# A change to a kernel

A Trainium2 kernel in raw Bass. Each change is traced through the code before it is run; then its result is given, and at the end why.

## The kernel

This version passes the check below. Parts that the changes do not touch are left out, as marked.

~~~python
import math
from contextlib import ExitStack
import numpy as np
import concourse.bass as bass
from concourse import mybir
F32 = mybir.dt.float32
BF16 = mybir.dt.bfloat16
I32 = mybir.dt.int32
U32 = mybir.dt.uint32
U8 = mybir.dt.uint8
ALU = mybir.AluOpType
ACT = mybir.ActivationFunctionType
AX = mybir.AxisListType
P = 128
NB = 4
NT = 4
NTOK = NB * NT * P
CK = 77
NE = 8
FF = 512
NC = FF // P
# ... lines 22 to 38 left out
        self.sem = ctx.enter_context(nc.semaphore(name))
# ... lines 40 to 42 left out
    def plan(self, phase, per, reps=1):
        self.base[phase] = (self.total, per)
        self.total += per * reps
    def after(self, phase, j=0, b=0):
        base, per = self.base[phase]
        return b * per + (base + j + 1)
# ... lines 49 to 51 left out
        self.full = Event(nc, ctx, name + "_full")
        self.drained = Event(nc, ctx, name + "_drained", credit=1)
    def plan(self, phase, per, reps=1):
        self.full.plan(phase, per, reps)
        self.drained.plan(phase, per, reps)
    def wait_empty(self, pe, phase, j=0, b=0):
        pe.wait_ge(self.drained.sem, self.drained.after(phase, j - 1, b))
    def wait_full(self, eng, phase, j=0, b=0):
        eng.wait_ge(self.full.sem, self.full.after(phase, j, b))
    def wait_drained(self, eng, phase, j=0, b=0):
        eng.wait_ge(self.drained.sem, self.drained.after(phase, j, b))
# ... lines 63 to 68 left out
def four_layers(nc, a, out):
    ctx = ExitStack()
    with ctx:
        def sb(name, shape, dt=F32):
            return ctx.enter_context(nc.sbuf_tensor(name, shape, dt))
        def event(name, credit=0):
            return Event(nc, ctx, name, credit)
        S = [Bank(nc, ctx, f"scores{i}") for i in range(3)]
        TB = [Bank(nc, ctx, f"probsT{i}") for i in range(2)]
        O = Bank(nc, ctx, "mixed")
        X = Bank(nc, ctx, "transposed")
        Y = Bank(nc, ctx, "result")
        BANKS = S + TB + [O, X, Y]
        x = sb("x", [P, NB * NT, P])
        xn = sb("xn", [P, NT, P])
        z = sb("z", [P, NT, P])
        xnT = sb("xnT", [P, NT * P])
        stats = sb("stats", [P, NT, 6])
        mv = sb("mv", [P, NT, 2])
        ve = sb("ve", [P, NT])
        rstd = sb("rstd", [P, NT])
        stats_z = sb("stats_z", [P, NT, 6])
        mv_z = sb("mv_z", [P, NT, 2])
        ve_z = sb("ve_z", [P, NT])
        rstd_z = sb("rstd_z", [P, NT])
        minus_half = sb("minus_half", [P, NT])
        eps5 = sb("eps5", [P, NT])
        eps12 = sb("eps12", [P, NT])
# ... lines 97 to 102 left out
        hT = sb("hT", [P, NC, 512])
        ident = sb("ident", [P, P])
# ... lines 105 to 114 left out
        GB = sb("GB", [P, NB, H16, CK])
# ... lines 116 to 165 left out
        wgc = sb("wgc", [P, NE + 2])
        cols3 = sb("cols3", [P, 2 + NC])
# ... lines 168 to 177 left out
        gbf = GB[:, :, :, :].rearrange("p b h k -> p (b h k)")
# ... lines 179 to 195 left out
        loaded = {}
        for n in ("x", "const", "w0", "ctx", "mask1", "mask3", "ffn0", "attn1", "ffn1", "attn2", "ffn2", "attn3", "small3", "ffn3"):
            loaded[n] = event("loaded_" + n)
# ... lines 199 to 206 left out
        passed = event("passed")
        pool_passed = event("pool_passed")
        mv_ready = event("mv_ready")
# ... lines 210 to 215 stand in the diff
        den_ready = event("den_ready")
        scaled_ready = event("scaled_ready")
        square_ready = [event(f"square_ready{c}") for c in range(NC)]
# ... lines 219 to 221 left out
        x_done = event("x_done")
# ... lines 223 to 230 left out
        base_added = event("base_added")
# ... lines 232 to 243 left out
        def load(eng, group, dst, src, **kw):
            loads[group] += 16
            eng.dma_start(dst, src, **kw).then_inc(loaded[group].sem, 16)
        ATT = {
# ... lines 248 to 253 left out
        def plan_norm(L):
            for e in (stats_ready, mv_ready, ve_ready, rstd_ready):
                e.plan(L, 2 if L in ("L2f", "L3f") else 1, NB)
            xn_ready.plan(L, 1, NB)
            if L in ("L2f", "L3f"):
                z_ready.plan(L, 1, NB)
        def plan_attention(L):
            c = ATT[L]
            plan_norm(L)
            if c["H"] == 2:
# ... lines 264 to 268 left out
                x_done.plan(L, 1, NB)
# ... lines 270 to 274 left out
            max_ready.plan(L, 3 if c["bias"] else 1, NB * NT)
            exp_ready.plan(L, NT, NB)
            den_ready.plan(L, 2 if c["fold"] else 1, NB * NT)
            if c["fold"]:
# ... lines 279 to 285 stand in the diff
            return None if i == 0 else LAYERS[i - 1]
        INNER = {"L2f", "L3f"}
        def ln_stats_dve(dve, L, b, j=0, stats=stats, mv=mv):
            if j == 0:
                p = prev_of(L, b)
                if p is None:
                    dve.wait_ge(loaded["x"].sem, 16)
                else:
                    dve.wait_ge(x_done.sem, x_done.after(p, 0, b))
            else:
                dve.wait_ge(xn_ready.sem, xn_ready.after(L, 0, b))
            for t in range(NT):
                last = dve.bn_stats(stats[:, t, :], x[:, b * NT + t, :] if j == 0 else xn[:, t, :])
            last.then_inc(stats_ready.sem, 1)
            dve.wait_ge(stats_ready.sem, stats_ready.after(L, j, b))
            dve.sem_inc(passed.sem, 1)
            for t in range(NT):
                last = dve.bn_aggr(mv[:, t, :], stats[:, t, :])
            last.then_inc(mv_ready.sem, 1)
        def ln_rstd_pool(pool, L, b, j=0, mv=mv, ve=ve, rstd=rstd):
            eps = eps12 if (L == "L3f" and j == 1) else eps5
            pool.wait_ge(mv_ready.sem, mv_ready.after(L, j, b))
            pool.tensor_tensor(ve[:, :], mv[:, :, 1], eps[:, :], ALU.add).then_inc(ve_ready.sem, 1)
            pool.wait_ge(ve_ready.sem, ve_ready.after(L, j, b))
            pool.tensor_tensor(rstd[:, :], ve[:, :], minus_half[:, :], ALU.pow).then_inc(rstd_ready.sem, 1)
        def ln_apply_dve(dve, L, b, j=0, mv=mv, rstd=rstd):
            dve.wait_ge(rstd_ready.sem, rstd_ready.after(L, j, b))
            if j == 0:
                wait_xn_free(dve, L, b)
            src = (lambda t: x[:, b * NT + t, :]) if j == 0 else (lambda t: xn[:, t, :])
            dst, ev = (xn, xn_ready) if j == 0 else (z, z_ready)
            for t in range(NT):
                last = dve.tensor_scalar(dst[:, t, :], src(t), mv[:, t, 0:1], rstd[:, t:t + 1],
                                         ALU.subtract, ALU.mult)
            last.then_inc(ev.sem, 1)
        def wait_xn_free(dve, L, b):
            xt = XT_UNIT[L]
            if isinstance(b, int) and b == 0:
# ... lines 324 to 330 left out
        def front_dve(dve, L, b):
            for j in range(2 if L in INNER else 1):
                ln_stats_dve(dve, L, b, j)
                ln_apply_dve(dve, L, b, j)
        def front_pool(pool, L, b):
            for j in range(2 if L in INNER else 1):
                ln_rstd_pool(pool, L, b, j)
        def early_norm(eng, name, L):
            i = LAYERS.index(L) + 1
            if i == len(LAYERS) or name not in ("dve", "pool"):
# ... lines 341 to 351 stand in the diff
            for t in range(NT):
                last = pe.transpose(X.t[:, t * P:(t + 1) * P], xn[:, t, :], ident[:, :])
            last.then_inc(X.full.sem, 1)
        def front_act(act, L, b, free=None):
            X.wait_full(act, L, XT_UNIT[L], b)
            if free is not None:
                free(act)
            act.activation(xnT[:, :], X.t[:, :], ACT.Copy).then_inc(X.drained.sem, 1)
        def scores_pe(pe, L, b, t, banks=(0, 1, 2)):
# ... lines 361 to 363 left out
            lhs = xnT[:, t * P:(t + 1) * P]
            for j in banks:
# ... lines 366 to 369 left out
                if c["mask"] is not None:
                    pe.matmul(o, identb[:, :], spread(c["mask"][:, b * NT + t, :], 1, h1 - h0),
                              start=True, stop=False)
                pe.matmul(o, lhs, c["G"][:, b, h0:h1, :], start=c["mask"] is None, stop=True)\
                    .then_inc(S[j].full.sem, 1)
        def shift_dve(dve, L, b, t):
# ... lines 376 to 385 left out
            if c["bias"]:
                dve.tensor_tensor(m, m, head_bias[:, :], ALU.add).then_inc(max_ready.sem, 1)
                dve.wait_ge(max_ready.sem, max_ready.after(L, k * t + 1, 0) + b * (k * NT))
                dve.tensor_tensor(m, m, head_bias[:, :], ALU.subtract).then_inc(max_ready.sem, 1)
                dve.wait_ge(max_ready.sem, max_ready.after(L, k * t + 2, 0) + b * (k * NT))
            for bk, h0, h1 in parts:
                dve.tensor_tensor(prob[:, t, h0 * CK:h1 * CK].rearrange("p (h k) -> p h k", k=CK),
                                  bk.t[:, 0:(h1 - h0) * CK].rearrange("p (h k) -> p h k", k=CK),
                                  spread(m[:, h0:h1], 2, CK), ALU.subtract).then_inc(bk.drained.sem, 1)
        def exp_act(act, L, b, t):
            c = ATT[L]
            S[2].wait_drained(act, L, t, b)
            act.activation(prob[:, t, :], prob[:, t, :], ACT.Exp, scale=c["scale"]).then_inc(exp_ready.sem, 1)
# ... lines 399 to 455 left out
        def probT_act(act, L, b, t, units=(0,)):
# ... lines 457 to 468 left out
        def mixed_dve(dve, L, b, t):
            c = ATT[L]
            if c["fold"]:
                bk, u = (O, Y)[t % 2], t // 2
                bk.wait_full(dve, L, u, b)
                ins = dve.tensor_tensor(x[:, b * NT + t, :], x[:, b * NT + t, :], bk.t[:, 0:P], ALU.add)
# ... lines 475 to 483 left out
                              spread(r, 2, dv), ALU.mult).then_inc(O.drained.sem, 1)
        def tail_transposes_pe(pe, L, b, done=NT - 1):
            O.wait_drained(pe, L, done, b)
# ... lines 487 to 495 stand in the diff
        def tail_project_pe(pe, L, b, unit=NT):
            c = ATT[L]
            O.wait_drained(pe, L, unit, b)
            for t in range(NT):
                last = pe.matmul(Y.t[:, t * P:(t + 1) * P], mixT[:, t * P:(t + 1) * P], c["wout"],
                                 start=c["row"] is None and t == 0, stop=t == NT - 1, skip_group_check=True)
            last.then_inc(Y.full.sem, 1)
        def tail_act(act, L, b, unit=NT):
            O.wait_full(act, L, unit, b)
            act.activation(mixT[:, :], O.t[:, :], ACT.Copy).then_inc(O.drained.sem, 1)
        def tail_dve(dve, L, b):
            if ATT[L]["fold"]:
                dve.wait_ge(Y.drained.sem, Y.drained.after(L, 1, b))
# ... lines 509 to 521 stand in the diff
                if front is not None:
                    front_pe(eng, L, front)
                if ahead is not None:
# ... lines 525 to 533 stand in the diff
                mix_pe(eng, L, b, t)
            elif name == "act":
                probT_act(eng, L, b, t, (0, 1))
                if front is not None:
# ... lines 538 to 543 stand in the diff
            elif name == "dve":
                if before is not None:
# ... lines 546 to 551 stand in the diff
                    if t < NT - 1:
                        normalise_dve(eng, L, b, t + 1)
                    elif ahead is not None:
                        normalise_dve(eng, L, b + 1, 0)
                if ahead is not None:
                    shift_dve(eng, L, *ahead)
                if stats is not None:
# ... lines 559 to 567 stand in the diff
                    elif ahead is not None:
                        normalise_pool(eng, L, b + 1, 0)
        def prepared_pe(pe, L):
            for bk in BANKS:
                if "prep" + L in bk.drained.base:
                    bk.wait_drained(pe, "prep" + L, bk.drained.base["prep" + L][1] - 1)
        def run_attention16(eng, name, L):
            fold = ATT[L]["fold"]
# ... lines 576 to 581 left out
            if fold and name in ("dve", "pool"):
                (normalise_dve if name == "dve" else normalise_pool)(eng, L, 0, 0)
            if L == "L1x" and name != "pool":
                {"pe": folded_values_pe, "act": folded_values_act, "dve": folded_values_dve}[name](eng)
            if L == "L3x" and name in ("pe", "act"):
                for part in range(5, PREP03_PARTS):
                    {"pe": prep03_pe, "act": prep03_act}[name](eng, L, part)
# ... lines 589 to 616 stand in the diff
            if i == 0:
                X.wait_drained(pe, L, 0, b)
            bk = S[i]
            bk.wait_empty(pe, L, 0, b)
            for u in range(2):
                t = 2 * i + u
                o = bk.t[:, u * 2 * CK:(u + 1) * 2 * CK]
                if t == 0:
                    pe.matmul(o, ident[:, :], spread(causal[:, :], 1, 2), start=True, stop=False)
                last = pe.matmul(o, xnT[:, t * P:(t + 1) * P], G2[:, b, :, :], start=t != 0, stop=True)
            last.then_inc(bk.full.sem, 1)
        def pair_shift_dve(dve, b, i):
# ... lines 629 to 634 left out
            dve.tensor_tensor(prob[:, i, 0:4 * CK].rearrange("p (q k) -> p q k", k=CK), v, spread(m, 2, CK),
                              ALU.subtract).then_inc(S[i].drained.sem, 1)
# ... lines 637 to 751 left out
        def prep03_pe(pe, L, part):
# ... lines 753 to 755 left out
            if part == 0:
                X.wait_empty(pe, ph_, 0)
                if first:
                    pe.wait_ge(made.sem, MADE)
                    pe.wait_ge(loaded["ctx"].sem, 16)
                    for b in range(NB):
                        last = pe.transpose(X.t[:, b * CK:(b + 1) * CK], ctx_tok[:, b, :], ident[0:CK, 0:CK])
                else:
                    pe.wait_ge(loaded["attn3"].sem, LOADS["attn3"])
# ... lines 765 to 767 left out
                if first:
                    pe.wait_ge(loaded["w0"].sem, LOADS["w0"])
                    O.wait_empty(pe, ph_, 0)
                    pe.transpose(O.t[:, 0:P], w0[:, 0, :], ident[:, :]).then_inc(O.full.sem, 1)
# ... lines 772 to 824 left out
        def prep03_dve(dve, L, part):
            ph_ = "prep" + L
            if 1 <= part <= NB:
# ... lines 828 to 832 left out
                if b == NB - 1:
                    dve.wait_ge(dve_prep.sem, dve_prep.after(ph_, NB - 1))
                    dve.sem_inc(Y.drained.sem, 1)
# ... lines 836 to 858 left out
        def prep1_pe(pe):
            L = "prepL1x"
            pe.wait_ge(loaded["attn1"].sem, LOADS["attn1"])
# ... lines 862 to 930 left out
        def prep1_dve(dve):
            L = "prepL1x"
            dve.wait_ge(loaded["mask1"].sem, LOADS["mask1"])
# ... lines 934 to 963 left out
        def prep2_pe(pe):
            L = "prepL2x"
            pe.wait_ge(loaded["attn2"].sem, LOADS["attn2"])
# ... lines 967 to 974 left out
            for h, (bk, src) in enumerate(((S[0], Y), (S[1], O))):
                src.wait_drained(pe, L)
# ... lines 977 to 1015 left out
        mean, scale, hi, lo = wsc[:, 0, 0:5], wsc[:, 0, 8:13], wsc[:, 1, 0:5], wsc[:, 1, 8:13]
        def ternary_scales_dve(dve):
            dve.wait_ge(loaded["ffn0"].sem, LOADS["ffn0"])
# ... lines 1019 to 1058 left out
        def prep_ffn0_pe(pe):
            L = "prepL0f"
            pe.wait_ge(loaded["ffn0"].sem, LOADS["ffn0"])
# ... lines 1062 to 1097 left out
        def proj_pe(pe, L, b, w, row, ready, halfway=None):
# ... lines 1099 to 1111 left out
        def x_rows(b):
            return x[:, b * NT:(b + 1) * NT, :] if isinstance(b, int) else x[:, bass.ds(b * NT, NT), :]
        def add_result_dve(dve, L, b):
# ... lines 1115 to 1118 left out
            dve.sem_inc(x_done.sem, 1)
        def run_ffn0(eng, name):
            L = "L0f"
            def squares(b, chunks):
                for c in chunks:
                    FC_BANKS[c].wait_drained(eng, L, 0, b)
                    eng.tensor_tensor(hT[:, c, :], hT[:, c, :], hT[:, c, :], ALU.mult).then_inc(square_ready[c].sem, 1)
            if name == "act":
                eng.wait_ge(zeroed.sem, 16)
            def relus(b):
                for c, bk in enumerate(FC_BANKS):
                    bk.wait_full(eng, L, 0, b)
                    eng.activation(hT[:, c, :], bk.t[:, :], ACT.Relu).then_inc(bk.drained.sem, 1)
# ... lines 1132 to 1168 left out
        WHOLE = NB * NT
# ... lines 1170 to 1172 left out
        for key, dims in (("xnT", (NB, 512)), ("weighted", (2, 4, P)), ("odd", (2, P)), ("sums", (NT, P)),
                          ("lg", (WHOLE, NE)), ("ex", (WHOLE, NE)), ("second", (WHOLE, NE)), ("top", (WHOLE, 8)),
                          ("index", (WHOLE, 8)), ("indexf", (WHOLE, 8)), ("gates", (WHOLE, NE)), ("gs", (4, WHOLE))):
# ... lines 1176 to 1201 left out
        def run_ffn1(eng, name):
# ... lines 1203 to 1210 left out
            def keep_xnT_act(b):
                X.wait_full(eng, L, 0, b)
                eng.activation(f1["xnT"][:, bass.ds(b, 1), :].squeeze(1), X.t[:, :], ACT.Copy)
                eng.activation(xnT[:, :], X.t[:, :], ACT.Copy).then_inc(X.drained.sem, 1)
            def logits_dve(b):
                O.wait_full(eng, L, 0, b)
                d = f1["lg"][:, b * NT:(b + 1) * NT, :] if isinstance(b, int) else f1["lg"][:, bass.ds(b * NT, NT), :]
                eng.tensor_tensor(d, O.t[:, 0:NT * NE].rearrange("p (t e) -> p t e", t=NT),
                                  spread(bg1[:, :], 1, NT), ALU.add).then_inc(O.drained.sem, 1)
            def gates_dve():
# ... lines 1221 to 1226 left out
                lg_, ex_, second, top, index, indexf, gs_ = (f1[i] for i in (
# ... lines 1228 to 1269 left out
            def stage_act(b, half):
                src = f1["xnT"][:, b, :] if isinstance(b, int) else f1["xnT"][:, bass.ds(b, 1), :].squeeze(1)
                c = slice(256 * half, 256 * half + 256)
                eng.activation(mixT[:, c], src[:, c], ACT.Copy).then_inc(lhs_ready.sem, 1)
            def weigh_act(b, t):
# ... lines 1275 to 1277 left out
                for e in range(4):
                    last = eng.activation(f1["weighted"][:, t % 2, e, :], bk.t[:, e * P:(e + 1) * P], ACT.Copy,
                                          scale=gsel[:, t, 4 + e:5 + e])
                last.then_inc(bk.drained.sem, 1)
            def sum_pool(b, t):
# ... lines 1283 to 1288 left out
                if t == 0:
                    eng.wait_ge(x_done.sem, x_done.after(L, 0, b - 1))
# ... lines 1291 to 1296 left out
            def weigh_dve(b, t):
# ... lines 1298 to 1303 left out
                eng.scalar_tensor_tensor(xt, part(0), g(0), xt, ALU.mult, ALU.add).then_inc(chain.sem, 1)
# ... lines 1305 to 1309 left out
                eng.scalar_tensor_tensor(odd, part(3), g(3), odd, ALU.mult, ALU.add).then_inc(bk.drained.sem, 1)
            def select_dve(b):
                src = gates1[:, b * NT:(b + 1) * NT, :] if isinstance(b, int) else gates1[:, bass.ds(b * NT, NT), :]
                eng.tensor_copy(gsel[:, :, :], src).then_inc(selected.sem, 1)
            def finish_dve(b):
                eng.wait_ge(pool_sum.sem, pool_sum.after(L, 3 * NT - 1, b))
                eng.tensor_tensor(x_rows(b), x_rows(b), f1["sums"], ALU.add).then_inc(base_added.sem, 1)
                eng.wait_ge(base_added.sem, base_added.after(L, 0, b))
# ... lines 1318 to 1375 left out
            else:
# ... lines 1377 to 1382 left out
                if name == "act":
# ... lines 1384 to 1387 left out
                    eng.activation(f1["ex"], f1["lg"], ACT.Exp).then_inc(gate_exp.sem, 1)
# ... lines 1389 to 1404 left out
        def run_ffn2(eng, name):
            L = "L2f"
            def front(b):
                if name == "pe":
                    front_pe(eng, L, b)
                    eng.wait_ge(z_ready.sem, z_ready.after(L, 0, b))
# ... lines 1411 to 1461 left out
            def last_linear(b):
# ... lines 1463 to 1472 left out
                elif name == "act":
                    Y.wait_full(eng, L, 0, b)
                    if b:
                        eng.wait_ge(x_done.sem, x_done.after(L, 0, b - 1))
                    eng.activation(gout[:, :], Y.t[:, :], ACT.Gelu).then_inc(Y.drained.sem, 1)
                elif name == "dve":
                    Y.wait_drained(eng, L, 0, b)
                    eng.tensor_tensor(x_rows(b), x_rows(b), gout[:, :].rearrange("p (t d) -> p t d", t=NT), ALU.add)\
                        .then_inc(x_done.sem, 1)
            if name == "pe":
                eng.wait_ge(loaded["ffn2"].sem, LOADS["ffn2"])
            if name == "act":
                eng.wait_ge(loaded["ffn2"].sem, LOADS["ffn2"])
            if name == "dve":
                eng.wait_ge(loaded["ffn2"].sem, LOADS["ffn2"])
            if name in ("pe", "act"):
                front(0)
            attn_linear(0)
            hidden(0, 0)
            if name in ("dve", "pool"):
                front(1)
            for b in range(NB):
                for t in range(NT - 1):
                    hidden(b, t + 1)
                    if t == 2 and b < NB - 1 and name in ("pe", "act"):
                        front(b + 1)
# ... lines 1499 to 1502 left out
                if name in ("dve", "pool") and b < NB - 2:
                    front(b + 2)
                elif b == NB - 2:
                    early_norm(eng, name, L)
                down(b, NT - 1)
                last_linear(b)
# ... lines 1509 to 1526 stand in the diff
            res_exp.plan(L, 1)
            TB[1].plan("place", 1)
            for bk in FC_BANKS + [Y]:
# ... lines 1530 to 1532 left out
                bk.plan("experts", NE // 2)
            O.plan("experts", NE // 2)
            Y.plan("experts", NE // 2)
            for bk in FC_BANKS + [Y]:
# ... lines 1537 to 1559 stand in the diff
            pool.wait_ge(z_ready.sem, z_ready.after(L, 0, b))
            pool.sem_inc(pool_passed.sem, 1)
            pool.tensor_tensor(dst, z[:, :, :], spread(nw_all, 1, NT), ALU.mult).then_inc(normed_ready.sem, 1)
            pool.wait_ge(normed_ready.sem, normed_ready.after(L, 0, b))
            pool.sem_inc(pool_passed.sem, 1)
# ... lines 1565 to 1615 stand in the diff
                            .then_inc(bk.full.sem, 1)
                    proj_pe(eng, ph, u, res_w2, 4, lambda pe, u_, c: FC_BANKS[c].wait_drained(pe, ph, 0, u_))
                elif name == "act":
                    for c, bk in enumerate(FC_BANKS):
                        bk.wait_full(eng, ph, 0, u)
                        eng.activation(hT[:, c, :], bk.t[:, :], ACT.Gelu_apprx_tanh, bias=cols3[:, 2 + c:3 + c])\
                            .then_inc(bk.drained.sem, 1)
                elif name == "dve":
                    Y.wait_full(eng, ph, 0, u)
                    for t in range(NT):
                        g = b * NT + t
                        xt = x[:, g, :]
                        ins = eng.scalar_tensor_tensor(xt, Y.t[:, t * P:(t + 1) * P],
                                                       coef0[:, g:g + 1] if isinstance(b, int)
                                                       else coef0[:, bass.ds(g, 1)], xt, ALU.mult, ALU.add)
# ... lines 1631 to 1644 left out
            elif name == "act":
                eng.wait_ge(res_step.sem, res_step.after(L, 3))
                eng.activation(f3["ex"], f3["lg"], ACT.Exp).then_inc(res_exp.sem, 1)
            elif name == "dve":
# ... lines 1649 to 1654 left out
                def step(ins):
                    nonlocal m
                    m += 1
# ... lines 1658 to 1664 stand in the diff
                for g in range(WHOLE):
                    last = eng.max(top[:, g, :], lg_[:, g, 0:NE])
                k(last)
                for g in range(WHOLE):
                    last = eng.max_index(index[:, g, :].bitcast(U32), top[:, g, :], lg_[:, g, 0:NE])
                k(last)
                k(eng.tensor_copy(expert_of, index[:, :, 0].bitcast(U32)))
                k(eng.tensor_tensor(chosen, spread(iota8[:, :], 1, WHOLE), spread(expert_of, 2, NE), ALU.is_equal))
# ... lines 1673 to 1676 left out
                step(eng.tensor_reduce(place, counted, AX.X, ALU.add))
                step(eng.tensor_scalar(kept, place, float(CAP), None, ALU.is_lt))
                step(eng.scalar_tensor_tensor(slot, expert_of, float(CAP), place, ALU.mult, ALU.add))
                step(eng.tensor_scalar(dropped, kept, -float(2 * NTOK), float(2 * NTOK), ALU.mult, ALU.add))
                step(eng.tensor_tensor(slot_put, slot, dropped, ALU.add))
                step(eng.tensor_tensor(slot_get, slot, kept, ALU.mult))
                eng.wait_ge(res_exp.sem, res_exp.after(L))
                k(eng.tensor_reduce(gs_[:, 0, :], ex_[:, :, 0:NE], AX.X, ALU.add))
# ... lines 1685 to 1703 left out
            if name != "pool":
                eng.wait_ge(loaded["ffn3"].sem, LOADS["ffn3"])
# ... lines 1706 to 1747 left out
            elif name == "dve":
                for e in range(NE):
                    bo = tile_out(e)
                    bo.wait_full(eng, "experts", e // 2)
                    eng.tensor_tensor(expert_out[:, 2 * e:2 * e + 2, :], bo.t[:, 0:256].rearrange("p (j d) -> p j d", j=2),
                                      spread(out_b_all[:, e, :], 1, 2), ALU.add).then_inc(bo.drained.sem, 1)
# ... lines 1754 to 1761 left out
            if name == "dve":
                Y.wait_drained(eng, "L3f late")
                for b in range(NB):
# ... lines 1765 to 1769 left out
                    last.then_inc(x_done.sem, 1)
        def route_constants_pool(pool):
            pool.wait_ge(x_done.sem, x_done.after("L2f", 0, NB - 1))
# ... lines 1773 to 1778 left out
        LOADS = {}
# ... lines 1780 to 1798 left out
        def start_pe(pe):
            for i in range(WAVES):
                if i == 0:
                    pe.wait_ge(loaded["const"].sem, LOADS["const"])
# ... lines 1803 to 1813 left out
        def start_dve(dve):
            dve.memset(ph[:, 0:1], 0.0).then_inc(phase_d.sem, 1)
            dve.memset(ones16[:, :], 1.0)
            dve.wait_ge(loaded["const"].sem, LOADS["const"])
# ... lines 1818 to 1862 left out
        def _(sp):
# ... lines 1864 to 1911 left out
            if len(LAYERS) > 7:
                sp.wait_ge(x_done.sem, x_done.after("L2f", 0, NB - 1))
# ... lines 1914 to 1927 left out
                sp.wait_ge(x_done.sem, x_done.after("L3x", 0, NB - 1))
# ... lines 1929 to 1939 left out
            for b in range(NB):
                sp.wait_ge(x_done.sem, x_done.after(LAYERS[-1], 0, b))
# ... lines 1942 to 1946 left out
            for n in loaded:
                if loads[n] and n != "const":
                    sp.wait_ge(loaded[n].sem, loads[n])
        @block.gpsimd
        def _(pool):
            for bk in BANKS:
                pool.sem_inc(bk.drained.sem, 1)
            pool.sem_inc(pool_sum.sem, pool_sum.credit)
            pool.sem_inc(normed_ready.sem, normed_ready.credit)
# ... lines 1956 to 1994 left out
            pool.memset(hT[:, :, :], 0.0).then_inc(zeros_made.sem, 1)
# ... lines 1996 to 2034 left out
        def _(dve):
            start_dve(dve)
            for L in LAYERS:
# ... lines 2038 to 2046 left out
                if L == "L3x":
                    dve.wait_ge(loaded["mask3"].sem, LOADS["mask3"])
                    dve.tensor_scalar(mask3[:, :, :], mask_raw[:, :, :], 1.0, MASKED, ALU.is_equal, ALU.mult)\
                        .then_inc(mask_made.sem, 1)
                if L == "L1f":
                    dve.wait_ge(loaded["ffn1"].sem, LOADS["ffn1"])
# ... lines 2053 to 2063 left out
        def _(pe):
            start_pe(pe)
            for L in LAYERS:
# ... lines 2067 to 2079 left out
                if L == "L1f":
                    pe.wait_ge(loaded["ffn1"].sem, LOADS["ffn1"])
# ... lines 2082 to 2135 left out
~~~

## The check

Each version is built for the chip and then run in the instruction-level simulator with its race detector on. The run must end, and the outputs must be finite and agree with the reference within bounds. A version can fail by a data race, a semaphore race, a deadlock, NaN or inf, wrong values, a read of memory that it has not written, or a refusal by the build. The simulator fills memory that was never written with NaN and refuses most reads of bytes that still belong to an earlier tile.

## Change 1, to the kernel above

~~~diff
--- before.py
+++ after.py
@@ -210,6 +210,11 @@
         ve_ready = event("ve_ready")
         rstd_ready = event("rstd_ready")
         xn_ready = event("xn_ready")
+        stats3_ready = event("stats3_ready")
+        mv3_ready = event("mv3_ready")
+        ve3_ready = event("ve3_ready")
+        rstd3_ready = event("rstd3_ready")
+        xn3_ready = event("xn3_ready")
         z_ready = event("z_ready")
         max_ready = event("max_ready")
         exp_ready = event("exp_ready")
@@ -279,7 +284,12 @@
                 scaled_ready.plan(L, NT, NB)
                 O.plan(L, 2, NB); Y.plan(L, 2, NB); X.plan(L, 1, NB)
             else:
-                O.plan(L, NT + 1, NB); Y.plan(L, 1, NB); X.plan(L, 1, NB)
+                O.plan(L, NT + 1, NB); X.plan(L, 1, NB)
+                if L == "L3x":
+                    Y.plan(L, 1)
+                    Y.plan("L3x with norm", 3, NB - 1)
+                else:
+                    Y.plan(L, 1, NB)
             x_done.plan(L, 1, NB)
         def prev_of(L, b):
             i = LAYERS.index(L)
@@ -341,11 +351,6 @@
                 return
             if LAYERS[i] != "L3f":
                 (front_dve if name == "dve" else front_pool)(eng, LAYERS[i], 0)
-            elif name == "dve":
-                ffn3_stats(eng, 0, 0)
-                ffn3_base(eng, 0)
-            else:
-                ffn3_rstd(eng, 0, 0)
         def front_pe(pe, L, b):
             pe.wait_ge(xn_ready.sem, xn_ready.after(L, 0, b))
             X.wait_empty(pe, L, XT_UNIT[L], b)
@@ -487,9 +492,13 @@
             for t in range(NT):
                 last = pe.transpose(O.t[:, t * P:(t + 1) * P], mix[:, t, :], ident[:, :])
             last.then_inc(O.full.sem, 1)
+        def projection_unit(L, b):
+            if L != "L3x":
+                return L, 0, b
+            return ("L3x", 0, 0) if isinstance(b, int) and b == 0 else ("L3x with norm", 2, b - 1)
         def tail_bias_pe(pe, L, b):
             c = ATT[L]
-            Y.wait_empty(pe, L, 0, b)
+            Y.wait_empty(pe, *projection_unit(L, b))
             if c["row"] is not None:
                 pe.matmul(Y.t[:, :], ones[0:1, :], spread(rows[0:1, c["row"], :], 1, NT), start=True, stop=False,
                           skip_group_check=True)
@@ -509,13 +518,14 @@
                 dve.wait_ge(O.drained.sem, O.drained.after(L, 1, b))
                 dve.sem_inc(x_done.sem, 1)
                 return
-            Y.wait_full(dve, L, 0, b)
+            Y.wait_full(dve, *projection_unit(L, b))
             xb = x[:, bass.ds(b * NT, NT), :] if not isinstance(b, int) else x[:, b * NT:(b + 1) * NT, :]
             dve.tensor_tensor(xb, xb, Y.t[:, :].rearrange("p (t d) -> p t d", t=NT), ALU.add)\
                 .then_inc(Y.drained.sem, 1)
-            dve.wait_ge(Y.drained.sem, Y.drained.after(L, 0, b))
+            Y.wait_drained(dve, *projection_unit(L, b))
             dve.sem_inc(x_done.sem, 1)
-        def attention_step(eng, name, L, b, t, before=None, ahead=None, front=None, stats=None, tail=None):
+        def attention_step(eng, name, L, b, t, before=None, ahead=None, front=None, stats=None, tail=None,
+                           ffn=None):
             fold = ATT[L]["fold"]
             if name == "pe":
                 transposes_pe(eng, L, b, t, (0, 1))
@@ -525,9 +535,13 @@
                     scores_pe(eng, L, *ahead, (0,))
                 if tail is not None:
                     tail_transposes_pe(eng, L, tail)
+                if ffn is not None and t == 0:
+                    ffn3_transposes_pe(eng, ffn)
                 if ahead is not None:
                     scores_pe(eng, L, *ahead, (1, 2))
                 transposes_pe(eng, L, b, t, (2,))
+                if ffn is not None and t == 0:
+                    ffn3_logits_pe(eng, ffn)
                 if tail is not None:
                     tail_bias_pe(eng, L, tail)
                     tail_project_pe(eng, L, tail)
@@ -538,6 +552,8 @@
                     front_act(eng, L, front)
                 if tail is not None:
                     tail_act(eng, L, tail)
+                if ffn is not None and t == 0:
+                    ffn3_keep_act(eng, ffn)
                 probT_act(eng, L, b, t, (2,))
                 if ahead is not None:
                     exp_act(eng, L, *ahead)
@@ -546,6 +562,10 @@
                     mixed_dve(eng, L, *before)
                     if fold and before[1] == NT - 1:
                         tail_dve(eng, L, before[0])
+                if ffn is not None and t == 3:
+                    ffn3_base(eng, ffn)
+                if ffn is not None and t == 0:
+                    ffn3_z(eng, ffn)
                 if stats is not None:
                     ln_stats_dve(eng, L, stats)
                 if fold:
@@ -559,9 +579,19 @@
                     ln_apply_dve(eng, L, stats)
                 if tail is not None and not fold:
                     tail_dve(eng, L, tail)
+                if ffn is not None and t == 2:
+                    ffn3_stats(eng, ffn, 0)
+                if ffn is not None and t == 3:
+                    ffn3_stats(eng, ffn, 1)
+                if ffn is not None and t == 0:
+                    ffn3_logits_dve(eng, ffn)
             elif name == "pool":
                 if stats is not None:
                     ln_rstd_pool(eng, L, stats)
+                if ffn is not None and t in (2, 3):
+                    ffn3_rstd(eng, ffn, t - 2)
+                if ffn is not None and t == 0:
+                    ffn3_normed(eng, ffn)
                 if fold:
                     if t < NT - 1:
                         normalise_pool(eng, L, b, t + 1)
@@ -589,28 +619,50 @@
             if L != "L0x" and name == "pe":
                 prepared_pe(eng, L)
             attention_step(eng, name, L, 0, 0, ahead=(0, 2))
-            with eng.Fori(0, NB - 1) as b:
-                attention_step(eng, name, L, b, 1, before=(b, 0), ahead=(b, 3), stats=b + 1)
-                attention_step(eng, name, L, b, 2, before=(b, 1), ahead=(b + 1, 0), front=b + 1)
-                attention_step(eng, name, L, b, 3, before=(b, 2), ahead=(b + 1, 1))
+            def batch(b, ffn=None):
+                attention_step(eng, name, L, b, 1, before=(b, 0), ahead=(b, 3), stats=b + 1, ffn=ffn)
+                attention_step(eng, name, L, b, 2, before=(b, 1), ahead=(b + 1, 0), front=b + 1, ffn=ffn)
+                attention_step(eng, name, L, b, 3, before=(b, 2), ahead=(b + 1, 1), ffn=ffn)
                 attention_step(eng, name, L, b + 1, 0, before=(b, 3), ahead=(b + 1, 2),
-                               tail=None if fold else b)
+                               tail=None if fold else b, ffn=ffn)
+            with_ffn = L == "L3x"
+            if with_ffn:
+                if name in ("pe", "act", "dve", "pool"):
+                    eng.wait_ge(loaded["small3"].sem, LOADS["small3"])
+                batch(0)
+                with eng.Fori(1, NB - 1) as b:
+                    batch(b, ffn=b - 1)
+            else:
+                with eng.Fori(0, NB - 1) as b:
+                    batch(b)
             b = NB - 1
-            attention_step(eng, name, L, b, 1, before=(b, 0), ahead=(b, 3))
-            attention_step(eng, name, L, b, 2, before=(b, 1))
+            ffn = b - 1 if with_ffn else None
+            attention_step(eng, name, L, b, 1, before=(b, 0), ahead=(b, 3), ffn=ffn)
+            attention_step(eng, name, L, b, 2, before=(b, 1), ffn=ffn)
             if name == "pool" and L == "L0x":
                 ternary_pool(eng)
             early_norm(eng, name, L)
-            attention_step(eng, name, L, b, 3, before=(b, 2))
+            attention_step(eng, name, L, b, 3, before=(b, 2), ffn=ffn)
             if name == "dve":
                 mixed_dve(eng, L, b, 3)
+                if with_ffn:
+                    ffn3_z(eng, ffn)
                 tail_dve(eng, L, b)
+                if with_ffn:
+                    ffn3_logits_dve(eng, ffn)
             elif not fold and name == "pe":
+                tail_transposes_pe(eng, L, b)
+                if with_ffn:
+                    ffn3_transposes_pe(eng, ffn)
+                    ffn3_logits_pe(eng, ffn)
                 tail_bias_pe(eng, L, b)
-                tail_transposes_pe(eng, L, b)
                 tail_project_pe(eng, L, b)
             elif not fold and name == "act":
                 tail_act(eng, L, b)
+                if with_ffn:
+                    ffn3_keep_act(eng, ffn)
+            elif with_ffn:
+                ffn3_normed(eng, ffn)
         PAIR_OUT = (O, S[2])
         def pair_scores_pe(pe, b, i):
             L = "L2x"
@@ -1509,18 +1561,29 @@
         RES_STEPS = 16
         f3 = {}
         at = NTOK * P // P
-        for key, dims in (("xnT", (NB, 512)), ("lg", (WHOLE, NE + 2)), ("ex", (WHOLE, NE + 2)), ("top", (WHOLE, 8)),
+        for key, dims in (("ex", (WHOLE, NE + 2)), ("top", (WHOLE, 8)),
                           ("index", (WHOLE, 8)), ("gs", (4, WHOLE))):
             size = int(np.prod(dims))
             f3[key] = flat[:, at:at + size].rearrange("p (a b) -> p a b", b=dims[1])
             at += size
         assert at <= NT * ROWS16
+        f3["lg"] = gbf[:, 4096:4096 + WHOLE * (NE + 2)].rearrange("p (a b) -> p a b", b=NE + 2)
+        xn3 = hT[:, 0, :].rearrange("p (t d) -> p t d", t=NT)
+        xnT3 = hT[:, 1, :]
+        def kept_xnT(b):
+            if isinstance(b, int):
+                return xnT[:, :] if b == NB - 1 else gbf[:, 2048 + 512 * b:2560 + 512 * b]
+            return gbf[:, 2048:4096].rearrange("p (b n) -> p b n", b=NB)[:, bass.ds(b, 1), :].squeeze(1)
+        def norm_unit(b, j):
+            return ("L3f norm", j, 0) if isinstance(b, int) and b == NB - 1 else ("L3x with norm", j, b)
         EARLY = NB - 1
         def plan_ffn3():
             L = "L3f"
-            plan_norm(L)
-            X.plan(L, 1, NB)
-            O.plan(L, 1, NB)
+            for e in (stats3_ready, mv3_ready, ve3_ready, rstd3_ready):
+                e.plan(L, 2, NB)
+            xn3_ready.plan(L, 1, NB)
+            z_ready.plan(L, 1, NB)
+            Y.plan("L3f norm", 2)
             base_added.plan(L, 1, NB)
             normed_ready.plan(L, 2, NB)
             res_step.plan(L, RES_STEPS)
@@ -1537,23 +1600,75 @@
                 bk.plan("L3f late", 1)
             x_done.plan(L, 1, NB)
         def ffn3_stats(dve, b, j):
-            ln_stats_dve(dve, "L3f", b, j, *((stats, mv) if j == 0 else (stats_z, mv_z)))
+            L = "L3f"
+            if j == 0:
+                dve.wait_ge(x_done.sem, x_done.after("L3x", 0, b))
+                if not (isinstance(b, int) and b == 0):
+                    dve.wait_ge(z_ready.sem, z_ready.after(L, 0, b - 1))
+            else:
+                dve.wait_ge(xn3_ready.sem, xn3_ready.after(L, 0, b))
+            for t in range(NT):
+                last = dve.bn_stats(stats_z[:, t, :], x[:, b * NT + t, :] if j == 0 else xn3[:, t, :])
+            last.then_inc(stats3_ready.sem, 1)
+            dve.wait_ge(stats3_ready.sem, stats3_ready.after(L, j, b))
+            dve.sem_inc(passed.sem, 1)
+            for t in range(NT):
+                last = dve.bn_aggr(mv_z[:, t, :], stats_z[:, t, :])
+            last.then_inc(mv3_ready.sem, 1)
         def ffn3_rstd(pool, b, j):
-            ln_rstd_pool(pool, "L3f", b, j, *((mv, ve, rstd) if j == 0 else (mv_z, ve_z, rstd_z)))
+            L = "L3f"
+            pool.wait_ge(mv3_ready.sem, mv3_ready.after(L, j, b))
+            pool.tensor_tensor(ve_z[:, :], mv_z[:, :, 1], (eps5, eps12)[j][:, :], ALU.add).then_inc(ve3_ready.sem, 1)
+            pool.wait_ge(ve3_ready.sem, ve3_ready.after(L, j, b))
+            pool.tensor_tensor(rstd_z[:, :], ve_z[:, :], minus_half[:, :], ALU.pow).then_inc(rstd3_ready.sem, 1)
         def ffn3_base(dve, b):
             L = "L3f"
+            dve.wait_ge(rstd3_ready.sem, rstd3_ready.after(L, 0, b))
             if not (isinstance(b, int) and b == 0):
                 dve.wait_ge(z_ready.sem, z_ready.after(L, 0, b - 1))
                 dve.wait_ge(base_added.sem, base_added.after(L, 0, b - 1))
-            ln_apply_dve(dve, L, b, 0)
-            dve.wait_ge(xn_ready.sem, xn_ready.after(L, 0, b))
-            dve.tensor_tensor(x_rows(b), x_rows(b), xn[:, :, :], ALU.add).then_inc(base_added.sem, 1)
+            for t in range(NT):
+                last = dve.tensor_scalar(xn3[:, t, :], x[:, b * NT + t, :], mv_z[:, t, 0:1], rstd_z[:, t:t + 1],
+                                         ALU.subtract, ALU.mult)
+            last.then_inc(xn3_ready.sem, 1)
+            dve.wait_ge(xn3_ready.sem, xn3_ready.after(L, 0, b))
+            dve.tensor_tensor(x_rows(b), x_rows(b), xn3, ALU.add).then_inc(base_added.sem, 1)
         def ffn3_z(dve, b):
             L = "L3f"
+            dve.wait_ge(rstd3_ready.sem, rstd3_ready.after(L, 1, b))
             if not (isinstance(b, int) and b == 0):
-                X.wait_full(dve, L, 0, b - 1)
+                Y.wait_full(dve, *norm_unit(b - 1, 0))
                 dve.wait_ge(normed_ready.sem, normed_ready.after(L, 0, b - 1))
-            ln_apply_dve(dve, L, b, 1, mv_z, rstd_z)
+            for t in range(NT):
+                last = dve.tensor_scalar(z[:, t, :], xn3[:, t, :], mv_z[:, t, 0:1], rstd_z[:, t:t + 1],
+                                         ALU.subtract, ALU.mult)
+            last.then_inc(z_ready.sem, 1)
+        def ffn3_transposes_pe(pe, b):
+            pe.wait_ge(z_ready.sem, z_ready.after("L3f", 0, b))
+            Y.wait_empty(pe, *norm_unit(b, 0))
+            for t in range(NT):
+                last = pe.transpose(Y.t[:, t * P:(t + 1) * P], z[:, t, :], ident[:, :])
+            last.then_inc(Y.full.sem, 1)
+        def ffn3_keep_act(act, b):
+            Y.wait_full(act, *norm_unit(b, 0))
+            if isinstance(b, int) and b == NB - 1:
+                act.activation(xnT[:, :], Y.t[:, :], ACT.Identity, scale=cols3[:, 0:1], bias=cols3[:, 1:2])\
+                    .then_inc(Y.drained.sem, 1)
+                return
+            act.activation(kept_xnT(b), Y.t[:, :], ACT.Identity, scale=cols3[:, 0:1], bias=cols3[:, 1:2])
+            act.activation(xnT3, Y.t[:, :], ACT.Identity, scale=cols3[:, 0:1], bias=cols3[:, 1:2])\
+                .then_inc(Y.drained.sem, 1)
+        def ffn3_logits_pe(pe, b):
+            src = xnT if isinstance(b, int) and b == NB - 1 else xnT3
+            Y.wait_empty(pe, *norm_unit(b, 1))
+            for t in range(NT):
+                last = pe.matmul(Y.t[:, t * 10:(t + 1) * 10], src[:, t * P:(t + 1) * P], wgc[:, :],
+                                 start=True, stop=True)
+            last.then_inc(Y.full.sem, 1)
+        def ffn3_logits_dve(dve, b):
+            Y.wait_full(dve, *norm_unit(b, 1))
+            d = f3["lg"][:, b * NT:(b + 1) * NT, :] if isinstance(b, int) else f3["lg"][:, bass.ds(b * NT, NT), :]
+            dve.tensor_copy(d, Y.t[:, 0:NT * 10].rearrange("p (t e) -> p t e", t=NT)).then_inc(Y.drained.sem, 1)
         def ffn3_normed(pool, b):
             L = "L3f"
             dst = normed[:, b * NT:(b + 1) * NT, :] if isinstance(b, int) else normed[:, bass.ds(b * NT, NT), :]
@@ -1565,51 +1680,25 @@
             pool.tensor_tensor(dst, dst, spread(nb_all, 1, NT), ALU.add).then_inc(normed_ready.sem, 1)
         def run_ffn3(eng, name):
             L = "L3f"
-            eng.wait_ge(loaded["small3"].sem, LOADS["small3"])
-            def logits_dve(b):
-                O.wait_full(eng, L, 0, b)
-                d = f3["lg"][:, b * NT:(b + 1) * NT, :] if isinstance(b, int) else f3["lg"][:, bass.ds(b * NT, NT), :]
-                eng.tensor_copy(d, O.t[:, 0:NT * 10].rearrange("p (t e) -> p t e", t=NT)).then_inc(O.drained.sem, 1)
+            last = NB - 1
             if name == "pe":
-                with eng.Fori(0, NB) as b:
-                    eng.wait_ge(z_ready.sem, z_ready.after(L, 0, b))
-                    X.wait_empty(eng, L, 0, b)
-                    for t in range(NT):
-                        last = eng.transpose(X.t[:, t * P:(t + 1) * P], z[:, t, :], ident[:, :])
-                    last.then_inc(X.full.sem, 1)
-                    X.wait_drained(eng, L, 0, b)
-                    O.wait_empty(eng, L, 0, b)
-                    for t in range(NT):
-                        last = eng.matmul(O.t[:, t * 10:(t + 1) * 10], xnT[:, t * P:(t + 1) * P], wgc[:, :],
-                                          start=True, stop=True)
-                    last.then_inc(O.full.sem, 1)
+                ffn3_transposes_pe(eng, last)
+                ffn3_logits_pe(eng, last)
             elif name == "act":
-                with eng.Fori(0, NB) as b:
-                    X.wait_full(eng, L, 0, b)
-                    eng.activation(f3["xnT"][:, bass.ds(b, 1), :].squeeze(1), X.t[:, :], ACT.Identity,
-                                   scale=cols3[:, 0:1], bias=cols3[:, 1:2])
-                    eng.activation(xnT[:, :], X.t[:, :], ACT.Identity, scale=cols3[:, 0:1], bias=cols3[:, 1:2])\
-                        .then_inc(X.drained.sem, 1)
+                ffn3_keep_act(eng, last)
             elif name == "dve":
-                with eng.Fori(0, NB - 1) as b:
-                    ffn3_stats(eng, b, 1)
-                    ffn3_stats(eng, b + 1, 0)
-                    ffn3_z(eng, b)
-                    ffn3_base(eng, b + 1)
-                    logits_dve(b)
-                ffn3_stats(eng, NB - 1, 1)
-                ffn3_z(eng, NB - 1)
-                logits_dve(NB - 1)
+                ffn3_stats(eng, last, 0)
+                ffn3_base(eng, last)
+                ffn3_stats(eng, last, 1)
+                ffn3_z(eng, last)
+                ffn3_logits_dve(eng, last)
             else:
-                with eng.Fori(0, NB - 1) as b:
-                    ffn3_rstd(eng, b, 1)
-                    ffn3_rstd(eng, b + 1, 0)
-                    ffn3_normed(eng, b)
-                ffn3_rstd(eng, NB - 1, 1)
-                ffn3_normed(eng, NB - 1)
+                ffn3_rstd(eng, last, 0)
+                ffn3_rstd(eng, last, 1)
+                ffn3_normed(eng, last)
             def mlp(b, ph, u):
                 if name == "pe":
-                    src = f3["xnT"][:, b, :] if isinstance(b, int) else f3["xnT"][:, bass.ds(b, 1), :].squeeze(1)
+                    src = kept_xnT(b)
                     for c, bk in enumerate(FC_BANKS):
                         bk.wait_empty(eng, ph, 0, u)
                         eng.matmul(bk.t[:, :], res_w1[:, c * P:(c + 1) * P], src, start=True, stop=True)\
@@ -1658,7 +1747,7 @@
                     ins.then_inc(route_step.sem, 1)
                     eng.wait_ge(route_step.sem, m)
                 lg_, ex_, top, index, gs_ = (f3[i] for i in ("lg", "ex", "top", "index", "gs"))
-                O.wait_drained(eng, L, 0, NB - 1)
+                Y.wait_drained(eng, *norm_unit(NB - 1, 1))
                 for i, (c0, c1) in enumerate(((0, NE), (NE, NE + 2))):
                     k(eng.tensor_reduce(gs_[:, i, :], lg_[:, :, c0:c1], AX.X, ALU.max))
                     k(eng.tensor_tensor(lg_[:, :, c0:c1], lg_[:, :, c0:c1], spread(gs_[:, i, :], 2, c1 - c0), ALU.subtract))
~~~

### Trace

1. The hunks, in order.
 - Five events are added: stats3, mv3, ve3, rstd3 and xn3.
 - Bank Y's plan for L3x becomes one unit `"L3x"` plus `Y.plan("L3x with norm", 3, NB - 1)`.
 - `early_norm` no longer starts L3f.
 - `projection_unit` maps the L3x projection onto unit 0 of `"L3x"`, or unit 2 of rep b-1. `tail_bias_pe` and `tail_dve` use it.
 - `attention_step` takes `ffn` and inserts the L3f norm, transposes, logits and drains on PE, ACT, DVE and Pool.
 - `run_attention16` peels batch 0, loops b = 1..2 with `ffn=b - 1`, and extends the epilogue with ffn = 2.
 - `f3["lg"]` and the kept xnT move into `gbf`; xn3 and xnT3 live in `hT`.
 - `plan_ffn3` and the `ffn3_*` helpers are rewritten onto Y.
 - `run_ffn3` keeps only batch 3.
 - The routing wait moves from O to Y.

2. Space in the `gbf` views. `kept_xnT` takes columns 2048..4095 and lg takes 4096..4255. GB holds 4·H16·77 columns per partition; with H16 = 16 that is 4928, so the views fit. The value of H16, and which G tensor L3x reads, are in left-out lines, so overlap with a live G cannot be settled here.

3. Norm chain, first loop trip (b = 1, ffn = 0).
 - At t=2 DVE runs `ffn3_stats(…, 0)`, waiting for x_done of L3x batch 0. DVE raised that itself in the peeled batch.
 - Pool at t=2 runs `ffn3_rstd` with j=0. DVE at t=3 opens with `ffn3_base`, which waits for rstd3 j=0, then ends with stats j=1. Pool at t=3 computes rstd j=1.
 - DVE at t=0 runs `ffn3_z`.
 - The symbolic b-1 makes `z_ready.after(L, 0, -1)` equal the phase base, already reached, and the Y wait falls below its base too. These waits pass.

4. Reuse of mv_z, rstd_z and xn3. Could a later write overtake a reader? The j=1 statistics wait on xn3_ready, which follows the apply's reads. The next batch's j=0 waits on z_ready of the previous batch, and `ffn3_base` also waits on base_added. Each overwrite has a completed wait behind its readers.

5. Bank Y on PE at t=0, trip b = 1, tail = 1, ffn = 0. Program order is `tail_transposes_pe`, then `ffn3_transposes_pe(eng, ffn)` (Y unit 0), scores, `transposes_pe(…, (2,))`, `ffn3_logits_pe(eng, ffn)` (Y unit 1), then `tail_bias_pe` and `tail_project_pe` (Y unit 2). This agrees with the plan's order of three units.

6. Drained values. Let D be Y.drained's base for `"L3x"`, credit included. `"L3x with norm"` then has base D+1. After the batch-0 projection is drained by `tail_dve`, the value is D+1.
 - Transposes: `wait_empty` j=0 needs after(-1) = D+1, which holds.
 - `ffn3_keep_act` raises the value to D+2.
 - Logits: j=1 needs D+2, which holds.
 - `tail_bias_pe`: `projection_unit` gives ("L3x with norm", 2, 0), so `wait_empty` needs after(1) = D+3.
 The only increment from D+2 to D+3 is the one in `ffn3_logits_dve`, on its `tensor_copy(…).then_inc(Y.drained.sem, 1)`.

7. Does DVE reach that copy? In the DVE branch at t=0 the order is `mixed_dve`, `ffn3_z`, `shift_dve`, then
 `if tail is not None and not fold: tail_dve(eng, L, tail)`
 and only after it
 `if ffn is not None and t == 0: ffn3_logits_dve(eng, ffn)`.
 `tail_dve` begins with `Y.wait_full(dve, *projection_unit(L, b))`, which is unit 2 of rep 0. With F the full base of `"L3x"`, that is F+1+3 = F+4. Full stands at F+1 after the batch-0 projection, F+2 after the transposes and F+3 after the logits. The fourth increment is the last matmul of `tail_project_pe`, which PE queues behind `tail_bias_pe`.

8. The cycle is closed. PE waits at `tail_bias_pe` for Y.drained ≥ D+3, which DVE gives only in `ffn3_logits_dve`. DVE waits earlier in its own program, in `tail_dve`, for Y.full ≥ F+4, which PE gives only after `tail_bias_pe`. The Trainium skill's architecture page states that each engine has its own instruction stream and that engines synchronise only through semaphores, so a blocked wait on DVE is not passed by the later copy.

9. Can anything break the cycle?
 - Is the fold branch taken? The diff's own Y plan for L3x sits in the branch for unfolded layers, and `tail_dve` reaches the changed `Y.wait_full` only when fold is false. If L3x were folded, "L3x with norm" would not be planned at all and the lookup would fail.
 - Spare credit: the bank's credit of 1 is already inside D, because the event's total starts with it and `wait_empty` asks for every prior unit's drain. The values in step 6 have no slack.
 - Other increments: among printed lines, Y.drained is otherwise raised by `prep03_dve` for its own phase and in other layers. ACT drains Y once per ffn, for the transposes, and that is counted.
 - The peeled batch 0 has ffn None, so its Y use is one unit and it passes. The block first appears in loop trip b = 1 at its last step.

10. The epilogue repeats the order. DVE does `ffn3_z`, `tail_dve(eng, L, b)`, then `ffn3_logits_dve`. PE does `ffn3_logits_pe` before `tail_bias_pe`. The same cycle stands there for rep 2, though it is not reached.

11. Remaining places, briefly.
 - small3's load point in the SP stream is left out; a load held behind L3x's end would be another hang and would not change the kind of failure.
 - `ffn3_normed` on Pool touches only SBUF z and normed as far as printed. The view behind `normed` is left out.
 - Race candidates: x rows of batch 0 are updated in `ffn3_base` after x_done for that batch. `hT` was last read in L2f by PE, and PE reaches L3x only later in its own order; the Trainium skill states that matmuls complete in program order.
 - In `ffn3_keep_act` ACT reads Y after the full count. PE's next write to Y waits for its drain, so no bank conflict appears in Y.

12. Weighing. The cycle of steps 6 to 8 follows from program order alone and holds on every schedule, in the first trip of the loop. The possible faults resting on left-out lines (GB's owner, small3's timing) are uncertain. The forecast is that the run stops with PE at the projection's wait for Y empty and DVE at the projection's wait for Y full.

Verdict before the run: it deadlocks (chance of passing: 3 in 100).

### Result

The version deadlocked.

~~~text
DeadlockException: Deadlock detected!
simulate(): machine quiescent with 8 timeline(s) still parked — deadlock:
  Core 0: PE waits for ACT, ACT waits for PE.
  The program has branches, so an instruction said to be still to come may never run.
  Core 0: PE is stuck at I-7054 (RegisterAlu, just before kernel.py:509): result_drained (Sem115) is 48 and must be >= 49. ACT I-1626 (Activation, kernel.py:1659) adds 1 on each pass of its loop, and ACT is stuck in that loop at I-1536; 13 more instructions would add to it.
  Core 0: ACT is stuck at I-1536 (Activation, kernel.py:472): probsT0_full (Sem106) is 110 and must be >= 111. PE I-6692 (Matmult, kernel.py:431) adds 1 on each pass of its loop, and PE is stuck in that loop at I-7054; 20 more instructions would add to it.
  Core 0: DVE is stuck at I-7654 (FusedRegOps, just before kernel.py:523): result_full (Sem114) is 48 and must be >= 49. PE I-7029 (Matmult, kernel.py:1650) adds 1 on each pass of its loop, and PE is stuck in that loop at I-7054; 13 more instructions would add to it.
  Core 0: SP is stuck at I-115 (DMACopy, kernel.py:251): x_done (Sem161) is 25 and must be >= 28. DVE I-3829 (EventSemaphore, just before kernel.py:1671) would add 1, but comes 3 instructions after I-7654, where DVE is stuck; 5 more instructions would add to it.
  Core 0: PL is stuck at I-527 (TensorTensor, kernel.py:318): mv_ready (Sem140) is 31 and must be >= 32. DVE I-3626 (BNStatsAggregate, kernel.p
~~~

## Trying a fix

Steps 6 to 8 found this cycle: PE lacks result_drained 49 (at 48), while DVE lacks result_full 49 (also at 48). The logits drain must precede the projection wait on DVE, matching PE and the three-unit plan. Step 10's epilogue needs the same exchange.

~~~diff
--- before.py
+++ after.py
@@ -578,4 +578,6 @@
                 if stats is not None:
                     ln_apply_dve(eng, L, stats)
+                if ffn is not None and t == 0:
+                    ffn3_logits_dve(eng, ffn)
                 if tail is not None and not fold:
                     tail_dve(eng, L, tail)
@@ -584,6 +586,4 @@
                 if ffn is not None and t == 3:
                     ffn3_stats(eng, ffn, 1)
-                if ffn is not None and t == 0:
-                    ffn3_logits_dve(eng, ffn)
             elif name == "pool":
                 if stats is not None:
@@ -648,7 +648,7 @@
                 if with_ffn:
                     ffn3_z(eng, ffn)
-                tail_dve(eng, L, b)
                 if with_ffn:
                     ffn3_logits_dve(eng, ffn)
+                tail_dve(eng, L, b)
             elif not fold and name == "pe":
                 tail_transposes_pe(eng, L, b)
~~~

DVE now drains the logits before asking for the projection. PE's logits need only `ffn3_z` and ACT's drain, and both stand ahead of that wait, as does `shift_dve`. All counts stay as planned. The remaining risk is a fault the hang hid: an overlap of `gbf` or `normed` with live data in left-out lines, or a race on `hT`. The printed orderings look sound, so a pass is likelier than not. Chance of passing: 84 in 100.

The patched version passed the check.

The run confirms the hang gone with both moves in (three hunks), not each alone; the patched version was not run on a chip. It cures the fault and gives up no part of the change. The forecast's "need only `ffn3_z` and ACT's drain" is too narrow: on PE the logits also stand behind `transposes_pe(eng, L, b, t, (2,))` and, in the loop step, the scores. No further place to mend shows in the printed code.

## Why change 1 failed

The deciding rule, from the code: where the producer waits for each drain of a bank before it fills the next unit, an in-order engine that drains several of the units must drain them in the order in which they are filled. The message's first line pairs PE with ACT, since ACT also raises result_drained, but ACT's drain is not the missing one. DVE's 49 is F+4, so result_full at 48 is F+3: the logits are filled, and PE fills them only after ACT's drain. What PE lacks is the drain in `ffn3_logits_dve`, behind DVE's own wait. Before the change Y held one unit per batch in L3x, the projection, and the L3f logits went through O in `run_ffn3`, so neither could block the other. A chip would hang too (not run): the Trainium skill's debugging page lists unsatisfiable semaphore waits as a cause of hangs.

The trace in hindsight. The forecast before the run was right, by the right cause. Steps 6 to 8 decided it, and step 9 placed the block in trip b = 1, which x_done at 25 bears out: 24 from six earlier layers and one from batch 0. One detail of step 3 is false: DVE at t=3 does not open with `ffn3_base`, since `mixed_dve(eng, L, *before)` stands in front of it; the verdict does not rest on it. Step 11 is also inexact where it says that `ffn3_normed` touches only z and normed: the printed lines read `nw_all` and `nb_all` as well, and the verdict does not rest on that either. The epilogue cycle of step 10 was not reached; the patched version has it reordered and runs through it. The small3 doubt of step 11 is settled: PE, ACT, DVE and Pool all got past that wait. The `gbf` overlap in step 2 and the remark on `hT`'s last reader in step 11 rest on left-out lines; the patched version keeps those placements and passes the check, which shows no fault from them there.

To carry over. When several units of one PSUM bank share a full/drained counter pair, list the fill order on the producer and the drain order on each in-order consumer; a consumer that waits for a later unit before draining an earlier one deadlocks if the producer needs that drain before it fills the later unit.
